# Input loading and buffer release in the `first_sums` phase, with separate semaphores for the two input streams

A Trainium2 kernel in raw Bass, reviewed for correctness before it was run.

## The reference

~~~python
import numpy as np
import jax
import jax.numpy as jnp
def _softmax(x, axis=-1):
    return jax.nn.softmax(x, axis=axis)
def _gelu(x):
    return jax.nn.gelu(x, approximate=True)
def _silu(x):
    return jax.nn.silu(x)
def _sigmoid(x):
    return jax.nn.sigmoid(x)
def _layernorm(x, axis=-1, eps=1e-05):
    m = jnp.mean(x, axis=axis, keepdims=True)
    v = jnp.var(x, axis=axis, keepdims=True)
    return (x - m) / jnp.sqrt(v + eps)
def _scatter_add(tgt, idx, src, axis=0):
    return tgt.at[idx].add(src)
def _segment_sum(src, seg, n):
    return jax.ops.segment_sum(src, seg, n)
kernel_name = 'mk_gnn_preln_d4_gnn_r8_b3effd'
def setup_inputs(seed: int=0):
    np.random.seed(seed)
    _w = jnp.asarray
    def _rec_inputs():
        import jax
        import jax.numpy as jnp
        _gk = jax.random.key(seed)
        x = -0.0005121 + 1.001 * jax.random.normal(jax.random.fold_in(_gk, 1), (12500, 32), jnp.float32)
        src = jax.random.randint(jax.random.fold_in(_gk, 2), (200000,), 0, 12500, jnp.int32)
        dst = jnp.minimum((12500 * jax.random.uniform(jax.random.fold_in(_gk, 3), (200000,)) ** 2.0).astype(jnp.int32), 99999)
        _o = jnp.argsort(dst, stable=True)
        src = src[_o]
        dst = dst[_o]
        edge_attr_10 = jax.random.uniform(jax.random.fold_in(_gk, 12), (200000, 10), jnp.float32, 0.0, 1)
        edge_attr_3 = 0.00109039 + 0.999626 * jax.random.normal(jax.random.fold_in(_gk, 13), (200000, 3), jnp.float32)
        edge_weight = jax.random.uniform(jax.random.fold_in(_gk, 15), (200000,), jnp.float32, 0.0, 0.999997)
        return (x, src, dst, edge_attr_10, edge_attr_3, edge_weight)
    x, src, dst, edge_attr_10, edge_attr_3, edge_weight = _rec_inputs()
    def _L0_gnn_setup():
        import jax, jax.numpy as jnp
        import numpy as np
        N_NODES = 12500
        N_EDGES = 200000
        DIM1 = 32
        LEAKY_SLOPE = 0.01
        key = jax.random.key(seed)
        k1, k2, k3, k4 = jax.random.split(key, 4)
        h = jax.random.normal(k1, (N_NODES, DIM1), dtype=jnp.float32)
        attn_w = jax.random.normal(k2, (2 * DIM1,), dtype=jnp.float32) * (1.0 / np.sqrt(2 * DIM1))
        src = jax.random.randint(k3, (N_EDGES,), 0, N_NODES, dtype=jnp.int32)
        dst = jax.random.randint(k4, (N_EDGES,), 0, N_NODES, dtype=jnp.int32)
        return {'h': h, 'attn_w': attn_w, 'src': src, 'dst': dst}
    _L0_gnn_all = _L0_gnn_setup()
    _L0_gnn_in = {k: v for k, v in _L0_gnn_all.items() if k in ('attn_w',)}
    del _L0_gnn_all
    def _L1_gnn_setup():
        import jax, jax.numpy as jnp
        import numpy as np
        N_NODES = 6250
        DEG = 16
        N_HEAD = 4
        F_IN = 32
        F_OUT = 32
        key = jax.random.key(seed)
        k_h, k_w, k_fw, k_fb = jax.random.split(key, 4)
        h = jax.random.normal(k_h, (N_NODES, F_IN), dtype=jnp.float32)
        src = jnp.repeat(jnp.arange(N_NODES, dtype=jnp.int64), DEG)
        offs = (jnp.arange(DEG, dtype=jnp.int64) + 1) * 97
        dst = (src.reshape(N_NODES, DEG) + offs[None, :]).reshape(-1) % N_NODES
        edge_index = jnp.stack([src, dst], axis=0)
        gain = 1.414
        bound_w = gain * np.sqrt(6.0 / (F_IN + F_OUT))
        w = jax.random.uniform(k_w, (N_HEAD, F_IN, F_OUT), jnp.float32, -bound_w, bound_w)
        bound_fc = np.sqrt(1.0 / (2 * F_OUT))
        fc_w = jax.random.uniform(k_fw, (1, 2 * F_OUT), jnp.float32, -bound_fc, bound_fc)
        fc_b = jax.random.uniform(k_fb, (1,), jnp.float32, -bound_fc, bound_fc)
        bias = jnp.zeros((F_OUT,), jnp.float32)
        return {'h': h, 'edge_index': edge_index, 'w': w, 'fc_w': fc_w, 'fc_b': fc_b, 'bias': bias}
    _L1_gnn_all = _L1_gnn_setup()
    _L1_gnn_in = {k: v for k, v in _L1_gnn_all.items() if k in ('w', 'fc_w', 'fc_b', 'bias')}
    del _L1_gnn_all
    def _L2_gnn_setup():
        import jax, jax.numpy as jnp
        import numpy as np
        MUL = 16
        MOUT = 8
        TANH_GAIN = 1.593
        INV_SQRT3 = 0.5773502691896258
        PW_S = 0.17677669529663687
        PW_V = 0.25
        def _w3j_121():
            s2, s6 = (2 ** 0.5, 6 ** 0.5)
            M = np.zeros((5, 3, 3))
            M[0, 0, 1] = M[0, 1, 0] = 1 / s2
            M[1, 1, 2] = M[1, 2, 1] = 1 / s2
            M[2] = np.diag([-1.0, -1.0, 2.0]) / s6
            M[3, 0, 2] = M[3, 2, 0] = 1 / s2
            M[4] = np.diag([1.0, -1.0, 0.0]) / s2
            return jnp.asarray(np.transpose(M, (1, 0, 2)) / 5 ** 0.5, jnp.float32)
        W3J121 = _w3j_121()
        def _sph(edge_vec):
            n = edge_vec / jnp.linalg.norm(edge_vec, axis=1, keepdims=True)
            x, y, z = (n[:, 0], n[:, 1], n[:, 2])
            y1 = 3.0 ** 0.5 * n
            s15 = 15.0 ** 0.5
            y2 = jnp.stack([s15 * x * y, s15 * y * z, 5.0 ** 0.5 / 2 * (3 * z * z - 1), s15 * x * z, s15 / 2 * (x * x - y * y)], axis=1)
            return (y1, y2)
        def _forward(x, edge_src, edge_dst, edge_vec, emb, norm, W1, W2):
            N, E = (x.shape[0], edge_src.shape[0])
            xs = jnp.concatenate([x[edge_src, :8], x[edge_dst, :8]], axis=1)
            xv = jnp.concatenate([x[edge_src, 8:].reshape(E, 8, 3), x[edge_dst, 8:].reshape(E, 8, 3)], axis=1)
            y1, y2 = _sph(edge_vec)
            h = 2.0 ** 0.5 * jax.nn.relu(emb @ W1 / 10.0 ** 0.5)
            w = (h @ W2 / 16.0 ** 0.5).reshape(E, 7, MUL, MOUT)
            wa_s, wb_s, wa_g, wb_g, wc, wd, we = [w[:, i] for i in range(7)]
            s_out = PW_S * (jnp.einsum('eu,euw->ew', xs, wa_s) + INV_SQRT3 * jnp.einsum('eui,ei,euw->ew', xv, y1, wb_s))
            g_out = PW_S * (jnp.einsum('eu,euw->ew', xs, wa_g) + INV_SQRT3 * jnp.einsum('eui,ei,euw->ew', xv, y1, wb_g))
            v_out = PW_V * (INV_SQRT3 * jnp.einsum('eu,ek,euw->ewk', xs, y1, wc) + INV_SQRT3 * jnp.einsum('eui,euw->ewi', xv, wd) + jnp.einsum('eui,ea,iak,euw->ewk', xv, y2, W3J121, we))
            s_act = TANH_GAIN * jnp.tanh(s_out)
            gates = TANH_GAIN * jnp.tanh(g_out)
            edge_ftr = jnp.concatenate([s_act, (gates[:, :, None] * v_out).reshape(E, 24)], axis=1) * norm[:, None]
            return jax.ops.segment_sum(edge_ftr, edge_dst, num_segments=N)
        key = jax.random.key(seed)
        ks = jax.random.split(key, 8)
        N, E = (6250, 37500)
        return {'x': jax.random.normal(ks[0], (N, 32), jnp.float32), 'edge_src': jax.random.randint(ks[1], (E,), 0, N), 'edge_dst': jax.random.randint(ks[2], (E,), 0, N), 'edge_vec': jax.random.normal(ks[3], (E, 3), jnp.float32), 'emb': jax.random.uniform(ks[4], (E, 10), jnp.float32), 'norm': jax.random.uniform(ks[5], (E,), jnp.float32), 'W1': jax.random.normal(ks[6], (10, 16), jnp.float32), 'W2': jax.random.normal(ks[7], (16, 896), jnp.float32)}
    _L2_gnn_all = _L2_gnn_setup()
    _L2_gnn_in = {k: v for k, v in _L2_gnn_all.items() if k in ('W1', 'W2')}
    del _L2_gnn_all
    def _L3_gnn_setup():
        import jax, jax.numpy as jnp
        import numpy as np
        N_NODES = 6250
        N_EDGES = 100000
        C_IN = 32
        C_OUT = 32
        BN_EPS = 1e-05
        def batch_norm(h, gamma, beta):
            mean = jnp.mean(h, axis=0)
            var = jnp.mean((h - mean) ** 2, axis=0)
            return (h - mean) * jax.lax.rsqrt(var + BN_EPS) * gamma + beta
        key = jax.random.key(seed)
        ks = jax.random.split(key, 8)
        x = jax.random.normal(ks[0], (N_NODES, C_IN), dtype=jnp.float32)
        edge_index = jax.random.randint(ks[1], (2, N_EDGES), 0, N_NODES, dtype=jnp.int64)
        s1 = 1.0 / np.sqrt(2 * C_IN)
        s2 = 1.0 / np.sqrt(C_OUT)
        W1 = jax.random.uniform(ks[2], (2 * C_IN, C_OUT), jnp.float32, -s1, s1)
        b1 = jax.random.uniform(ks[3], (C_OUT,), jnp.float32, -s1, s1)
        W2 = jax.random.uniform(ks[4], (C_OUT, C_OUT), jnp.float32, -s2, s2)
        b2 = jax.random.uniform(ks[5], (C_OUT,), jnp.float32, -s2, s2)
        gamma1 = jnp.ones((C_OUT,), jnp.float32)
        beta1 = jnp.zeros((C_OUT,), jnp.float32)
        gamma2 = jnp.ones((C_OUT,), jnp.float32)
        beta2 = jnp.zeros((C_OUT,), jnp.float32)
        return {'x': x, 'W1': W1, 'b1': b1, 'gamma1': gamma1, 'beta1': beta1, 'W2': W2, 'b2': b2, 'gamma2': gamma2, 'beta2': beta2, 'edge_index': edge_index}
    _L3_gnn_all = _L3_gnn_setup()
    _L3_gnn_in = {k: v for k, v in _L3_gnn_all.items() if k in ('W1', 'b1', 'gamma1', 'beta1', 'W2', 'b2', 'gamma2', 'beta2')}
    del _L3_gnn_all
    return {'x': x, 'src': src, 'dst': dst, 'edge_attr_10': edge_attr_10, 'edge_attr_3': edge_attr_3, 'edge_weight': edge_weight, 'L0_gnn_attn_w': _L0_gnn_in['attn_w'], 'L1_gnn_w': _L1_gnn_in['w'], 'L1_gnn_fc_w': _L1_gnn_in['fc_w'], 'L1_gnn_fc_b': _L1_gnn_in['fc_b'], 'L1_gnn_bias': _L1_gnn_in['bias'], 'L2_gnn_W1': _L2_gnn_in['W1'], 'L2_gnn_W2': _L2_gnn_in['W2'], 'L3_gnn_W1': _L3_gnn_in['W1'], 'L3_gnn_b1': _L3_gnn_in['b1'], 'L3_gnn_gamma1': _L3_gnn_in['gamma1'], 'L3_gnn_beta1': _L3_gnn_in['beta1'], 'L3_gnn_W2': _L3_gnn_in['W2'], 'L3_gnn_b2': _L3_gnn_in['b2'], 'L3_gnn_gamma2': _L3_gnn_in['gamma2'], 'L3_gnn_beta2': _L3_gnn_in['beta2']}
def reference(x, src, dst, edge_attr_10, edge_attr_3, edge_weight, L0_gnn_attn_w, L1_gnn_w, L1_gnn_fc_w, L1_gnn_fc_b, L1_gnn_bias, L2_gnn_W1, L2_gnn_W2, L3_gnn_W1, L3_gnn_b1, L3_gnn_gamma1, L3_gnn_beta1, L3_gnn_W2, L3_gnn_b2, L3_gnn_gamma2, L3_gnn_beta2):
    import jax
    import jax.numpy as jnp
    def _L0_gnn_ref(h, attn_w, src, dst):
        import jax, jax.numpy as jnp
        import numpy as np
        N_NODES = 12500
        N_EDGES = 200000
        DIM1 = 32
        LEAKY_SLOPE = 0.01
        N, d = h.shape
        s_src = h @ attn_w[:d]
        s_dst = h @ attn_w[d:]
        e = s_src[src] + s_dst[dst]
        e = jnp.where(e >= 0, e, LEAKY_SLOPE * e)
        m = jax.ops.segment_max(e, dst, num_segments=N)
        ex = jnp.exp(e - m[dst])
        denom = jax.ops.segment_sum(ex, dst, num_segments=N)
        alpha = ex / denom[dst]
        out = jax.ops.segment_sum(h[src] * alpha[:, None], dst, num_segments=N)
        return out
    def _L1_gnn_ref(h, edge_index, w, fc_w, fc_b, bias):
        import jax, jax.numpy as jnp
        import numpy as np
        N_NODES = 6250
        DEG = 16
        N_HEAD = 4
        F_IN = 32
        F_OUT = 32
        n_head, f_in, f_out = w.shape
        n = h.shape[0]
        src, dst = (edge_index[0], edge_index[1])
        hp = jnp.einsum('nf,hfo->hno', h, w)
        w_src = fc_w[0, :f_out]
        w_dst = fc_w[0, f_out:]
        a_src = jnp.einsum('hnf,f->hn', hp, w_src)
        a_dst = jnp.einsum('hnf,f->hn', hp, w_dst)
        e = a_src[:, src] + a_dst[:, dst] + fc_b[0]
        e = jax.nn.leaky_relu(e, negative_slope=0.2)
        seg_max = jax.ops.segment_max(e.T, src, num_segments=n)
        e = jnp.exp(e - seg_max.T[:, src])
        seg_sum = jax.ops.segment_sum(e.T, src, num_segments=n)
        att = e / seg_sum.T[:, src]
        msg = att[:, :, None] * hp[:, dst, :]
        agg = jax.vmap(lambda m: jax.ops.segment_sum(m, src, num_segments=n))(msg)
        out = agg.mean(axis=0) + bias
        return out
    def _L2_gnn_ref(x, edge_src, edge_dst, edge_vec, emb, norm, W1, W2):
        import jax, jax.numpy as jnp
        import numpy as np
        MUL = 16
        MOUT = 8
        TANH_GAIN = 1.593
        INV_SQRT3 = 0.5773502691896258
        PW_S = 0.17677669529663687
        PW_V = 0.25
        def _w3j_121():
            s2, s6 = (2 ** 0.5, 6 ** 0.5)
            M = np.zeros((5, 3, 3))
            M[0, 0, 1] = M[0, 1, 0] = 1 / s2
            M[1, 1, 2] = M[1, 2, 1] = 1 / s2
            M[2] = np.diag([-1.0, -1.0, 2.0]) / s6
            M[3, 0, 2] = M[3, 2, 0] = 1 / s2
            M[4] = np.diag([1.0, -1.0, 0.0]) / s2
            return jnp.asarray(np.transpose(M, (1, 0, 2)) / 5 ** 0.5, jnp.float32)
        W3J121 = _w3j_121()
        def _sph(edge_vec):
            n = edge_vec / jnp.linalg.norm(edge_vec, axis=1, keepdims=True)
            x, y, z = (n[:, 0], n[:, 1], n[:, 2])
            y1 = 3.0 ** 0.5 * n
            s15 = 15.0 ** 0.5
            y2 = jnp.stack([s15 * x * y, s15 * y * z, 5.0 ** 0.5 / 2 * (3 * z * z - 1), s15 * x * z, s15 / 2 * (x * x - y * y)], axis=1)
            return (y1, y2)
        def _forward(x, edge_src, edge_dst, edge_vec, emb, norm, W1, W2):
            N, E = (x.shape[0], edge_src.shape[0])
            xs = jnp.concatenate([x[edge_src, :8], x[edge_dst, :8]], axis=1)
            xv = jnp.concatenate([x[edge_src, 8:].reshape(E, 8, 3), x[edge_dst, 8:].reshape(E, 8, 3)], axis=1)
            y1, y2 = _sph(edge_vec)
            h = 2.0 ** 0.5 * jax.nn.relu(emb @ W1 / 10.0 ** 0.5)
            w = (h @ W2 / 16.0 ** 0.5).reshape(E, 7, MUL, MOUT)
            wa_s, wb_s, wa_g, wb_g, wc, wd, we = [w[:, i] for i in range(7)]
            s_out = PW_S * (jnp.einsum('eu,euw->ew', xs, wa_s) + INV_SQRT3 * jnp.einsum('eui,ei,euw->ew', xv, y1, wb_s))
            g_out = PW_S * (jnp.einsum('eu,euw->ew', xs, wa_g) + INV_SQRT3 * jnp.einsum('eui,ei,euw->ew', xv, y1, wb_g))
            v_out = PW_V * (INV_SQRT3 * jnp.einsum('eu,ek,euw->ewk', xs, y1, wc) + INV_SQRT3 * jnp.einsum('eui,euw->ewi', xv, wd) + jnp.einsum('eui,ea,iak,euw->ewk', xv, y2, W3J121, we))
            s_act = TANH_GAIN * jnp.tanh(s_out)
            gates = TANH_GAIN * jnp.tanh(g_out)
            edge_ftr = jnp.concatenate([s_act, (gates[:, :, None] * v_out).reshape(E, 24)], axis=1) * norm[:, None]
            return jax.ops.segment_sum(edge_ftr, edge_dst, num_segments=N)
        return _forward(x, edge_src, edge_dst, edge_vec, emb, norm, W1, W2)
    def _L3_gnn_ref(x, W1, b1, gamma1, beta1, W2, b2, gamma2, beta2, edge_index):
        import jax, jax.numpy as jnp
        import numpy as np
        N_NODES = 6250
        N_EDGES = 100000
        C_IN = 32
        C_OUT = 32
        BN_EPS = 1e-05
        def batch_norm(h, gamma, beta):
            mean = jnp.mean(h, axis=0)
            var = jnp.mean((h - mean) ** 2, axis=0)
            return (h - mean) * jax.lax.rsqrt(var + BN_EPS) * gamma + beta
        row, col = (edge_index[0], edge_index[1])
        ef = jnp.concatenate([x[row], x[col]], axis=-1)
        h = jax.nn.relu(batch_norm(ef @ W1 + b1, gamma1, beta1))
        h = jax.nn.relu(batch_norm(h @ W2 + b2, gamma2, beta2))
        out = jax.ops.segment_sum(h, row, num_segments=x.shape[0])
        return out
    edge_index = jnp.stack([src, dst])
    h = jnp.maximum(_layernorm(x, axis=-1), 0.0)
    x = x + _L0_gnn_ref(h, L0_gnn_attn_w, src, dst)
    h = jnp.maximum(_layernorm(x, axis=-1), 0.0)
    x = x + _L1_gnn_ref(h, edge_index, L1_gnn_w, L1_gnn_fc_w, L1_gnn_fc_b, L1_gnn_bias)
    h = jnp.maximum(_layernorm(x, axis=-1), 0.0)
    x = x + _L2_gnn_ref(h, src, dst, edge_attr_3, edge_attr_10, edge_weight, L2_gnn_W1, L2_gnn_W2)
    h = jnp.maximum(_layernorm(x, axis=-1), 0.0)
    x = x + _L3_gnn_ref(h, L3_gnn_W1, L3_gnn_b1, L3_gnn_gamma1, L3_gnn_beta1, L3_gnn_W2, L3_gnn_b2, L3_gnn_gamma2, L3_gnn_beta2, edge_index)
    return x
_drawn_inputs = setup_inputs
def setup_inputs(seed=0):
    import zlib
    import numpy as np
    out = dict(_drawn_inputs(seed))
    spreads = {'L1_gnn_bias': (0.0, 0.1),
     'L3_gnn_gamma1': (1.0, 0.2),
     'L3_gnn_beta1': (0.0, 0.1),
     'L3_gnn_gamma2': (1.0, 0.2),
     'L3_gnn_beta2': (0.0, 0.1)}
    factors = {'L0_gnn_attn_w': 4.259, 'L3_gnn_b1': 8.0, 'L3_gnn_b2': 8.0}
    for name, (base, spread) in spreads.items():
        noise = np.random.default_rng([zlib.crc32(name.encode()), seed]).standard_normal(out[name].shape)
        drawn = base * np.exp(spread * noise) if base else spread * noise
        out[name] = jnp.asarray(drawn.astype(out[name].dtype))
    for name, factor in factors.items():
        out[name] = (out[name] * factor).astype(out[name].dtype)
    return out
~~~

## The kernel before

This version passed the check below.

Parts that the change does not touch are left out, as marked.

~~~python
import math
from contextlib import ExitStack
import concourse.bass as bass
from concourse import mybir
ALU = mybir.AluOpType
ACT = mybir.ActivationFunctionType
AX = mybir.AxisListType
F32 = mybir.dt.float32
BF16 = mybir.dt.bfloat16
I32 = mybir.dt.int32
P = 128
N, E, D = 12500, 200000, 32
EC = 1568
EP = P * EC
NPAD = EP - E
NC_ = 98
NN = P * NC_
NB = -(-NC_ // 4)
HI = NN // P
SG = 28
STAGES = EC // SG
RT = 16
NEG = -3.0e38
HEADS = 4
LN_EPS = 1e-5
# ... lines 26 to 29 left out
class Phase:
# ... lines 31 to 35 left out
    def sb(self, name, shape, dt=F32):
        return self.stack.enter_context(self.nc.sbuf_tensor(f"{self.name}_{name}", shape, dt))
    def ps(self, name, shape, dt=F32):
        return self.stack.enter_context(self.nc.psum_tensor(f"{self.name}_{name}", shape, dt))
    def sem(self, name):
        s = self.nc.alloc_semaphore(f"{self.name}_{name}")
# ... lines 42 to 65 left out
def setup(nc, K):
    with phase(nc, "setup") as ph:
# ... lines 68 to 70 left out
        with nc.Block() as block:
# ... lines 72 to 78 left out
            def _(g):
# ... lines 80 to 83 left out
                g.wait_ge(s_sel, 4)
                g.affine_select(out=K.ident[:], in_=K.ident[:], compare_op=ALU.not_equal, fill=1.0,
                                base=0, pattern=[[-1, P]], channel_multiplier=1).then_inc(s_sel, 1)
                g.affine_select(out=K.tri[:], in_=K.tri[:], compare_op=ALU.is_gt, fill=0.0,
                                base=0, pattern=[[-1, P]], channel_multiplier=1).then_inc(s_sel, 1)
                g.tensor_copy(K.pcol[:], K.pcol_i[:]).then_inc(s_sel, 1)
# ... lines 90 to 93 left out
            def _(sp):
                n = 0
                def copy(dst, src):
                    nonlocal n
                    sp.dma_start(dst, src).then_inc(s_copy, 16)
                    n += 16
                copy(K.src[0:E].rearrange("(a b) -> a b", a=64), K.in_src.rearrange("(a b) -> a b", a=64))
                copy(K.dst[0:E].rearrange("(a b) -> a b", a=64), K.in_dst.rearrange("(a b) -> a b", a=64))
                copy(K.emb[0:E * 10].rearrange("(a b) -> a b", a=128), K.in_emb.rearrange("e w -> (e w)").rearrange("(a b) -> a b", a=128))
# ... lines 103 to 105 left out
                c = NPAD // 64
                copy(K.src[E:EP].rearrange("(a b) -> a b", a=64), padi[:])
                copy(K.dst[E:EP].rearrange("(a b) -> a b", a=64), padi[:])
                copy(K.emb[E * 10:EP * 10].rearrange("(a b) -> a b", a=64), padf[:])
# ... lines 110 to 113 left out
            def _(act):
                act.wait_ge(s_const, 4)
                n = 0
                rows = N // NC_
                xf = K.in_x.rearrange("n d -> (n d)")
                for a, b in ((0, 112), (112, rows)):
                    act.dma_start(K.X[a:b, :], xf[a * NC_ * D:b * NC_ * D].rearrange("(p f) -> p f", p=b - a)).then_inc(s_x, 16)
                    n += 16
                left = (N - rows * NC_) * D
                act.dma_start(K.X[rows:rows + 1, 0:left], xf[rows * NC_ * D:N * D].rearrange("(p f) -> p f", p=1)).then_inc(s_x, 16)
                act.wait_ge(s_x, n + 16)
def load_keys(nc, K):
    with phase(nc, "keys") as ph:
# ... lines 127 to 136 left out
        with nc.Block() as block:
            @block.sync
            def _(sp):
                sp.dma_start(ki[:, 0, :], K.src.rearrange("(p c) -> p c", p=P)).then_inc(s_in, 16)
                sp.dma_start(ki[:, 1, :], K.dst.rearrange("(p c) -> p c", p=P)).then_inc(s_in, 16)
                sp.wait_ge(s_m, 1)
# ... lines 143 to 190 left out
class Histogram:
# ... lines 192 to 206 left out
    def vector_start(self, v):
        S = self
# ... lines 209 to 214 left out
    def vector_rows(self, v):
        S = self
# ... lines 217 to 231 left out
    def tensor_start(self, pe):
        S = self
        pe.wait_ge(S.s_zero, 1)
        pe.matmul(S.cnt[:], S.end_sb[:, 0:HI], S.end_sb[:], start=True, stop=False, skip_group_check=True)
    def count(self, pe, k, j):
        S = self
        return pe.matmul(S.cnt[:], S.oh_hi[k][:, j, :], S.oh_lo[k][:, j, :], start=False, stop=False, skip_group_check=True)
    def tensor_rows(self, pe):
        S = self
# ... lines 241 to 246 left out
    def tensor_end(self, pe):
        S = self
# ... lines 249 to 251 left out
    def store(self, q):
        S = self
# ... lines 254 to 257 left out
class Ranks:
    def __init__(self, nc, K, ph, hist, other):
# ... lines 260 to 269 left out
        self.look = [ph.ps(f"rk_look{k}", [P, P]) for k in range(2)]
        names = ("oh", "used", "rows", "rows_used")
        self.s_oh, self.s_used, self.s_rows, self.s_rows_used = ([ph.sem(f"rk_{x}{k}") for k in range(2)] for x in names)
        self.s_run, self.s_copied, self.s_look, self.s_read, self.s_own, self.s_junk = (
            ph.sem(f"rk_{x}") for x in ("run", "copied", "look", "read", "own", "junk"))
    def vector(self, v):
        S, K = self, self.K
# ... lines 277 to 281 left out
        X = S.other
# ... lines 283 to 332 left out
    def tensor(self, pe):
        S, K = self, self.K
        X = S.other
# ... lines 336 to 356 left out
class Gather:
    def __init__(self, nc, K, ph, table, width, idx):
        self.nc, self.K, self.ph, self.table, self.width, self.idx = nc, K, ph, table, width, idx
        self.ix = [ph.sb(f"g_ix{k}", [P, SG], I32) for k in range(2)]
        self.st = [ph.sb(f"g_st{k}", [P, SG, width]) for k in range(2)]
        names = ("ix_in", "rows", "out", "free")
        self.s_ix, self.s_rows, self.s_out, self.s_free = ([ph.sem(f"g_{x}{k}") for k in range(2)] for x in names)
    def gpsimd(self, g):
        S = self
        with g.Fori(0, STAGES // 2) as i:
            for k in range(2):
                g.wait_ge(S.s_ix[k], 16 * i + 16)
                g.wait_ge(S.s_free[k], i + 1)
                g.nop(nofuse=True)
                for j in range(SG):
# ... lines 372 to 375 left out
def store_gathered(G, sp, out, attn):
    w = G.width
    for k in range(2):
        G.load_index(sp, k, k)
        sp.sem_inc(G.s_free[k], 1)
    def turn(i, last):
        for k in range(2):
# ... lines 383 to 391 left out
            if not last:
                sp.sem_inc(G.s_free[k], 1)
    with sp.Fori(0, STAGES // 2 - 1) as i:
        turn(i, False)
    turn(STAGES // 2 - 1, True)
def sort_and_gather(nc, K):
    with phase(nc, "sort") as ph:
        G = Gather(nc, K, ph, K.table0, 33, K.src)
# ... lines 400 to 402 left out
        ZW = 6272
        zero = ph.sb("zero", [P, ZW])
        s_z, s_zero = ph.sem("z"), ph.sem("zeroed")
        with nc.Block() as block:
            @block.gpsimd
# ... lines 408 to 413 left out
            def _(v):
                v.memset(zero[:], 0.0).then_inc(s_z, 1)
                hs.vector_start(v)
                hs.vector_rows(v)
# ... lines 418 to 430 left out
            def _(act):
                act.wait_ge(s_z, 1)
                k = 0
                for arr in K.zeroed:
# ... lines 435 to 445 left out
def rank_rows_and_counts(rk, act):
    S = rk
# ... lines 448 to 466 left out
def layernorm(v, act, ph, K, sems):
# ... lines 468 to 470 left out
    X = K.X[:].rearrange("p (c d) -> p c d", d=D)
    H = K.H[:, 0:NC_, :]
# ... lines 473 to 490 left out
def table0(nc, K):
    with phase(nc, "t0") as ph:
# ... lines 493 to 498 left out
        with nc.Block() as block:
# ... lines 500 to 506 left out
            def _(v):
# ... lines 508 to 510 left out
                H = K.H[:, 0:NC_, :]
# ... lines 512 to 556 left out
def carries(nc, K, O):
    with phase(nc, f"ca_{O.name}") as ph:
# ... lines 559 to 563 left out
        with nc.Block() as block:
# ... lines 565 to 583 left out
            def _(pe):
                pe.wait_ge(s_wide, 1)
                pe.transpose(pt[:], wide[:], K.ident[:]).then_inc(s_t, 1)
def mend_and_read(nc, K, name, O, rows, W, ends, op, out):
    pieces = [(a, min(a + 64, W)) for a in range(0, W, 64)]
    with phase(nc, name) as ph:
# ... lines 590 to 595 left out
        with nc.Block() as block:
# ... lines 597 to 622 left out
            def _(g):
                g.indirect_dma_start(row[:], None, rows, bass.IndirectOffsetOnAxis(ap=O.mend_i[:], axis=0)).then_inc(s_row, 16)
                g.wait_ge(s_mended, 1)
                g.indirect_dma_start(rows, bass.IndirectOffsetOnAxis(ap=O.mend_i[:], axis=0), row[:], None).then_inc(s_back, 16)
                g.wait_ge(s_back, 16)
                for c in range(NC_):
                    g.indirect_dma_start(out[:, c, :], None, rows,
                                         bass.IndirectOffsetOnAxis(ap=O.last_i[:, c:c + 1], axis=0)).then_inc(s_out, 16)
                g.wait_ge(s_out, 16 * NC_)
def put_starts(nc, K, name, O, tile, W, fill, table, init):
    with phase(nc, name) as ph:
        s_put, s_tab, s_init = ph.sem("put"), ph.sem("tab"), ph.sem("init")
        with nc.Block() as block:
# ... lines 636 to 640 left out
            def _(g):
                for c in range(NC_):
                    g.indirect_dma_start(fill, bass.IndirectOffsetOnAxis(ap=O.fill_i[:, c:c + 1], axis=0),
                                         tile[:, c, :], None).then_inc(s_put, 16)
                g.wait_ge(s_tab, 16)
                g.indirect_dma_start(init, None, table, bass.IndirectOffsetOnAxis(ap=O.first_i[:], axis=0)).then_inc(s_init, 16)
                g.wait_ge(s_put, 16 * NC_)
                g.wait_ge(s_init, 16)
def max_scan(nc, K, name, O, vals, rows, W, ends):
    with phase(nc, name) as ph:
        neg = ph.sb("neg", [P, EC])
        m = ph.sb("m", [P, EC, W])
        s_own, s_m, s_out = ph.sem("own"), ph.sem("m"), ph.sem("out")
        with nc.Block() as block:
# ... lines 655 to 664 left out
            def _(sp):
                sp.wait_ge(s_m, 1)
                sp.dma_start(rows[0:EP, :].rearrange("(p c) w -> p (c w)", p=P), m[:].rearrange("p c w -> p (c w)")).then_inc(s_out, 16)
                sp.wait_ge(s_out, 16)
def bound(nc, K, name, b, top, out, W, slope):
# ... lines 670 to 680 left out
def exponentials(nc, K, name, O, vals, fill, init, W, slope, ex):
    HC = EC // 2
    with phase(nc, name) as ph:
# ... lines 684 to 687 left out
        with nc.Block() as block:
            @block.sync
            def _(sp):
                for half in range(2):
                    if half:
                        sp.wait_ge(s_f, 1)
                    sp.dma_start(f[:].rearrange("p c w -> p (c w)"),
                                 fill[0:EP, :].rearrange("(p c) w -> p (c w)", p=P)[:, half * HC * 2 * W:(half + 1) * HC * 2 * W]).then_inc(s_in, 16)
            @block.vector
            def _(v):
# ... lines 698 to 725 left out
def weighted_sums(nc, K, name, O, rows, Win, ex, W, out, CH):
    WO = W * (D + 1)
    with phase(nc, name) as ph:
        inp = [ph.sb(f"in{k}", [P, CH, Win]) for k in range(2)]
        acc = [ph.sb(f"acc{k}", [P, CH, WO]) for k in range(2)]
        state = ph.sb("state", [P, WO])
        s_in, s_used, s_terms, s_acc, s_out, s_free = (
            [ph.sem(f"{x}{k}") for k in range(2)] for x in ("in", "used", "terms", "acc", "out", "free"))
        s_own = ph.sem("own")
        pairs = EC // CH // 2
        with nc.Block() as block:
            @block.sync
            def _(sp):
                with sp.Fori(0, pairs) as i:
                    for k in range(2):
                        sp.wait_ge(s_used[k], i + 1)
                        sp.dma_start(inp[k][:].rearrange("p c w -> p (c w)"),
                                     rows.rearrange("(p c) -> p c", p=P)[:, bass.ds((i * 2 + k) * (CH * Win), CH * Win)]).then_inc(s_in[k], 16)
            @block.gpsimd
            def _(g):
                for k in range(2):
                    g.sem_inc(s_used[k], 1)
                with g.Fori(0, pairs) as i:
                    for k in range(2):
                        col = (i * 2 + k) * CH
                        g.wait_ge(s_in[k], 16 * i + 16)
                        g.wait_ge(s_free[k], i + 1)
                        for h in range(W):
                            x = ex[:, h, bass.ds(col, CH)]
# ... lines 755 to 777 left out
            def _(act):
                for k in range(2):
                    act.sem_inc(s_free[k], 1)
                with act.Fori(0, pairs) as i:
                    for k in range(2):
# ... lines 783 to 785 left out
                        act.wait_ge(s_out[k], 16 * i + 16)
                        act.sem_inc(s_free[k], 1)
def permute(nc, K, name, O, fill, init, W, WO, out):
    with phase(nc, name) as ph:
        inp = [ph.sb(f"in{k}", [P, SG, W]) for k in range(2)]
        buf = [ph.sb(f"buf{k}", [P, SG, WO]) for k in range(2)]
        ix = [ph.sb(f"ix{k}", [P, SG], I32) for k in range(2)]
        s_in, s_used, s_buf, s_put, s_free = ([ph.sem(f"{x}{k}") for k in range(2)] for x in ("in", "used", "buf", "put", "free"))
        s_own = ph.sem("own")
        pairs = STAGES // 2
        keyed = WO > W
        with nc.Block() as block:
            @block.sync
            def _(sp):
                with sp.Fori(0, pairs) as i:
                    for k in range(2):
                        t = i * 2 + k
                        sp.wait_ge(s_used[k], i + 1)
                        sp.wait_ge(s_free[k], i + 1)
                        sp.dma_start(inp[k][:].rearrange("p c w -> p (c w)"),
                                     fill[0:EP, :].rearrange("(p c) w -> p (c w)", p=P)[:, bass.ds(t * (SG * W), SG * W)]).then_inc(s_in[k], 16)
                        sp.dma_start(ix[k][:], K.pos_i.rearrange("(p c) -> p c", p=P)[:, bass.ds(t * SG, SG)]).then_inc(s_in[k], 16)
            @block.vector
# ... lines 809 to 838 left out
            def _(act):
                for k in range(2):
                    act.sem_inc(s_free[k], 1)
                with act.Fori(0, pairs) as i:
                    for k in range(2):
                        act.wait_ge(s_put[k], (16 * SG) * i + 16 * SG)
                        act.sem_inc(s_free[k], 1)
def store_pos(nc, K):
    with phase(nc, "pos") as ph:
# ... lines 848 to 858 left out
def unpack(nc, K, rows, W, vals):
    CH = 196
    with phase(nc, "unpack") as ph:
# ... lines 862 to 867 left out
        with nc.Block() as block:
            @block.sync
            def _(sp):
                with sp.Fori(0, pairs) as i:
                    for k in range(2):
                        sp.wait_ge(s_a[k], i + 1)
                        sp.wait_ge(s_v[k], i + 1)
                        sp.dma_start(inp[k][:].rearrange("p c w -> p (c w)"),
                                     rows.rearrange("(p c) w -> p (c w)", p=P)[:, bass.ds((i * 2 + k) * (CH * W), CH * W)]).then_inc(s_in[k], 16)
                sp.wait_ge(s_key, 1)
                sp.dma_start(prev[1:P, :], key[0:P - 1, EC - 1:EC]).then_inc(s_prev, 16)
# ... lines 879 to 907 left out
MUL, MOUT, KH = 16, 8, 16
KD = 10
FW = 96
NOUT = 48
WA = NOUT * KD
WB = NOUT * KH
BANK = 512
AHEAD = 4
TANH_GAIN = 1.593
INV_SQRT3 = 0.5773502691896258
PW_S, PW_V = 0.17677669529663687, 0.25
def edge_weights(nc, K, wall):
    c0 = math.sqrt(2.0) / math.sqrt(10.0) / 4.0
    r32 = math.sqrt(1.5)
    with phase(nc, "wall") as ph:
# ... lines 923 to 926 left out
        cc = ph.sb("cc", [32, 1])
        s_z, s_in, s_own, s_done, s_out = (ph.sem(x) for x in ("z", "in", "own", "done", "out"))
        W2 = K.in_W2.rearrange("k (i u w) -> i u k w", i=7, u=MUL)
        with nc.Block() as block:
            @block.sync
            def _(sp):
# ... lines 933 to 935 left out
                for r in range(3):
                    for n, i in enumerate((5, 6)):
                        sp.dma_start(b[16 * r:16 * r + 16, n, :, :], W2[i]).then_inc(s_in, 16)
                sp.wait_ge(s_z, 1)
                sp.wait_ge(s_done, 1)
                for k0, k1, c in ((0, KD, 0), (KD, KH, WA)):
# ... lines 942 to 949 left out
            def _(v):
                st = Steps(v, s_own)
                v.memset(wall[:], 0.0).then_inc(s_z, 1)
                st.step(v.memset(cc[:], r32 * PW_V * c0))
                st.step(v.memset(cc[0:16, :], PW_V * c0))
# ... lines 955 to 987 left out
def edge_network(nc, K, O, table, fill, init, wall, n, gain, out):
    with phase(nc, "net") as ph:
        G = Gather(nc, K, ph, table, D, K.src)
        hd = [ph.sb(f"hd{k}", [P, SG, D]) for k in range(2)]
        F = [ph.sb(f"F{k}", [P, SG, FW]) for k in range(2)]
# ... lines 993 to 1002 left out
        pf = [b[0:FW, BANK - P:BANK] for b in pB]
        names = ("in", "xs", "cp", "emb", "F", "Fused", "res", "out", "free")
        s_in, s_xs, s_cp, s_emb, s_F, s_Fu, s_res, s_out, s_free = ([ph.sem(f"{x}{k}") for k in range(2)] for x in names)
        (s_own, s_tr, s_fT, s_P, s_B, s_h, s_pr, s_pa, s_red, s_tanh_in, s_tanh, s_z) = (
            ph.sem(x) for x in ("own", "tr", "fT", "P", "B", "h", "pr", "pa", "red", "tanh_in", "tanh", "z"))
        pairs = STAGES // 2
        per = 2 * SG
        PAIRS = SG // 2
# ... lines 1011 to 1015 left out
        with nc.Block() as block:
# ... lines 1017 to 1020 left out
            def _(sp):
                def load_rows(i, k):
                    t = i * 2 + k
                    sp.wait_ge(s_cp[k], i + 1)
                    sp.dma_start(hd[k][:].rearrange("p c w -> p (c w)"),
                                 fill[0:EP, :].rearrange("(p c) w -> p (c w)", p=P)[:, bass.ds(t * (SG * D), SG * D)]).then_inc(s_in[k], 16)
                    G.load_index(sp, k, t)
                    sp.sem_inc(G.s_free[k], 1)
                def load_emb(i, k):
                    sp.wait_ge(s_Fu[k], i + 1)
                    sp.dma_start(F[k][:, :, 80:90],
                                 K.emb.rearrange("(p c w) -> p c w", p=P, w=10)[:, bass.ds((i * 2 + k) * SG, SG), :]).then_inc(s_emb[k], 16)
                def store(i, k):
# ... lines 1034 to 1036 left out
                    sp.wait_ge(s_out[k], 16 * i + 16)
                    sp.sem_inc(s_free[k], 1)
                def turn(i, first=False, left=3):
                    if left > 1:
# ... lines 1041 to 1048 left out
                    if left > 1:
                        load_emb(i + 1, 1)
                sp.wait_ge(s_z, 1)
                for k in range(2):
                    load_rows(0, k)
# ... lines 1054 to 1062 left out
            def _(v):
# ... lines 1064 to 1066 left out
                st.step(v.tensor_copy(last[:], init))
                v.sem_inc(s_z, 1)
                st.step(v.memset(res[1][:, SG - 1, :], 0.0))
                def hold(i, k, c0, c1):
# ... lines 1071 to 1103 left out
                def outputs(i, k, part):
# ... lines 1105 to 1116 left out
                    elif part == 2:
                        v.wait_ge(s_tanh, t + 1)
                        v.wait_ge(s_free[k], i + 1)
                        st.did(v.tensor_tensor(res[k][:, :, 0:8], ok[:, :, 0:8], gg, ALU.mult))
                        st.did(v.tensor_tensor(ok[:, :, 8:16], ok[:, :, 8:16], gg, ALU.mult))
# ... lines 1122 to 1210 left out
            def _(act):
                act.sem_inc(s_fT, 2)
                act.sem_inc(s_red, 2)
                for k in range(2):
                    act.sem_inc(s_free[k], 1)
                    act.sem_inc(s_cp[k], 1)
                def place(i, k, part):
# ... lines 1218 to 1229 left out
                        if part == 7:
                            ins.then_inc(s_cp[k], 1)
                def copy_features(q, j):
                    act.wait_ge(s_tr, q + 1)
                    act.copy(fT[j % 2][:], pf[j % AHEAD]).then_inc(s_fT, 1)
                def squash(i, k):
                    act.wait_ge(s_tanh_in, i * 2 + k + 1)
                    act.activation(o[k][:, :, 0:16], o[k][:, :, 0:16], ACT.Tanh).then_inc(s_tanh, 1)
                def turn(i, k, less, more):
                    for j in range(SG):
                        a, c, b = j % AHEAD, j % 2, j // 2 % 2
                        q = i * per + k * SG + j
                        if j + 1 < SG or more:
                            copy_features(q + 1, j + 1)
                        act.wait_ge(s_B, q + 1)
                        act.wait_ge(s_pr, q + 1)
                        act.activation(hk[a][:], pB[a][:, WB - WA:WB - WA + KH], ACT.Relu).then_inc(s_h, 1)
                        act.wait_ge(s_h, q + 1)
                        act.wait_ge(s_red, i * SG + k * PAIRS + j // 2 + 1)
                        for u in range(KD, KH):
                            ins = act.activation(pr[b][:, c, :, u], pB[a][:, 0:WB - WA].rearrange("p (o k) -> p o k", k=KH - KD)[:, :, u - KD],
                                                 ACT.Copy, scale=hk[a][:, u:u + 1])
                        ins.then_inc(s_pa, 1)
                        if more and 11 <= j < 19:
                            place(*following(i, k), j - 11)
                        if less and j == 4:
                            squash(*prior(i, k))
                for part in range(8):
                    place(0, 0, part)
                copy_features(0, 0)
                turn(0, 0, False, True)
                turn(0, 1, True, True)
                with act.Fori(0, pairs - 2) as i:
                    turn(i + 1, 0, True, True)
                    turn(i + 1, 1, True, True)
                turn(pairs - 1, 0, True, True)
                turn(pairs - 1, 1, True, False)
                squash(pairs - 1, 1)
BN_EPS = 1e-5
CB = 112
def first_sums(nc, K, O, fill, init, rows, out, stats):
    CH = CB
    with phase(nc, "z") as ph:
        a = [ph.sb(f"a{k}", [P, CH, D]) for k in range(2)]
        b = [ph.sb(f"b{k}", [P, CH, D]) for k in range(2)]
        sq = ph.sb("sq", [P, CH, D])
        last = ph.sb("last", [P, D])
        one = ph.sb("one", [P, 1])
        zz = ph.sb("zz", [P, 448])
        p1, p2 = ph.ps("p1", [1, 448]), ph.ps("p2", [1, 448])
        s_in, s_z, s_out, s_free = ([ph.sem(f"{x}{k}") for k in range(2)] for x in ("in", "z", "out", "free"))
        s_own, s_sq, s_pe, s_one, s_fin = (ph.sem(x) for x in ("own", "sq", "pe", "one", "fin"))
        pairs = EC // CH // 2
        with nc.Block() as block:
            @block.sync
            def _(sp):
                with sp.Fori(0, pairs) as i:
                    for k in range(2):
                        t = i * 2 + k
                        sp.wait_ge(s_free[k], i + 1)
                        for x, src in ((a, fill[0:EP, :]), (b, rows)):
                            sp.dma_start(x[k][:].rearrange("p c w -> p (c w)"),
                                         src.rearrange("(p c) w -> p (c w)", p=P)[:, bass.ds(t * (CH * D), CH * D)]).then_inc(s_in[k], 16)
            @block.vector
            def _(v):
                st = Steps(v, s_own)
                st.did(v.memset(one[:], 1.0))
                st.did(v.memset(zz[:], 0.0))
                st.step(v.tensor_copy(last[:], init))
                v.sem_inc(s_one, 1)
                with v.Fori(0, pairs) as i:
                    st.loop(i, 2 * (D + 2))
                    for k in range(2):
                        col = (i * 2 + k) * CH
                        v.wait_ge(s_in[k], 32 * i + 32)
                        for c in range(D):
                            st.did(v.tensor_tensor_scan(a[k][:, :, c], O.keep[:, bass.ds(col, CH)], a[k][:, :, c],
                                                        last[:, c:c + 1], ALU.mult, ALU.add))
                        st.settle()
                        st.did(v.tensor_copy(last[:], a[k][:, CH - 1, :]))
                        st.step(v.tensor_tensor(b[k][:], a[k][:], b[k][:], ALU.add))
                        v.sem_inc(s_z[k], 1)
                    st.end_loop(pairs)
                v.wait_ge(s_fin, 1)
                st.did(v.tensor_copy(stats[:, 0, :], p1[:]))
                st.did(v.tensor_copy(stats[:, 1, :], p2[:]))
                st.settle()
            @block.scalar
            def _(act):
                for k in range(2):
                    act.sem_inc(s_free[k], 1)
                act.sem_inc(s_pe, 1)
                with act.Fori(0, pairs) as i:
                    for k in range(2):
                        t = i * 2 + k
                        act.wait_ge(s_z[k], i + 1)
                        act.dma_start(out.rearrange("(p c) w -> p (c w)", p=P)[:, bass.ds(t * (CH * D), CH * D)],
                                      b[k][:].rearrange("p c w -> p (c w)")).then_inc(s_out[k], 16)
                        act.wait_ge(s_pe, t + 1)
                        act.activation(sq[:], b[k][:], ACT.Square).then_inc(s_sq, 1)
                        act.wait_ge(s_pe, t + 2)
                        act.wait_ge(s_out[k], 16 * i + 16)
                        act.sem_inc(s_free[k], 1)
            @block.tensor
            def _(pe):
                pe.wait_ge(s_one, 1)
                pe.matmul(p1[:], one[:], zz[:], start=True, stop=False, skip_group_check=True)
                pe.matmul(p2[:], one[:], zz[:], start=True, stop=False, skip_group_check=True)
                with pe.Fori(0, pairs) as i:
                    for k in range(2):
                        t = i * 2 + k
                        pe.wait_ge(s_z[k], i + 1)
                        bf, sf = b[k][:].rearrange("p c w -> p (c w)"), sq[:].rearrange("p c w -> p (c w)")
                        for m in range(CH * D // 448):
                            pe.matmul(p1[:], one[:], bf[:, 448 * m:448 * m + 448], start=False, stop=False, skip_group_check=True)
                        pe.wait_ge(s_sq, t + 1)
                        for m in range(CH * D // 448):
                            mm = pe.matmul(p2[:], one[:], sf[:, 448 * m:448 * m + 448], start=False, stop=False, skip_group_check=True)
                        mm.then_inc(s_pe, 1)
                pe.matmul(p1[:], one[:], zz[:], start=False, stop=True, skip_group_check=True)
                pe.matmul(p2[:], one[:], zz[:], start=False, stop=True, skip_group_check=True).then_inc(s_fin, 1)
def bn_coefficients(v, st, s_a, s_b, total, total_sq, pad, gamma, beta, scale, shift, t, eps):
    st.step(v.tensor_tensor(t, pad, pad, ALU.mult))
    st.step(v.scalar_tensor_tensor(out=total, in0=pad, scalar=-float(NPAD), in1=total, op0=ALU.mult, op1=ALU.add))
    st.step(v.scalar_tensor_tensor(out=total_sq, in0=t, scalar=-float(NPAD), in1=total_sq, op0=ALU.mult, op1=ALU.add))
    st.did(v.tensor_scalar(total, total, 1.0 / E, None, ALU.mult))
    st.step(v.tensor_scalar(total_sq, total_sq, 1.0 / E, None, ALU.mult))
    st.step(v.tensor_tensor(t, total, total, ALU.mult))
    st.step(v.tensor_tensor(t, total_sq, t, ALU.subtract))
    st.step(v.tensor_scalar(t, t, 0.0, None, ALU.max))
    v.sem_inc(s_a, 1)
    v.wait_ge(s_b, 1)
    st.step(v.reciprocal(t, t))
# ... lines 1363 to 1401 left out
def second_product(nc, K, z, coef, out, sums):
    G7, NCH = CB // 16, EC // CB
    with phase(nc, "y") as ph:
# ... lines 1405 to 1412 left out
        py = [ph.ps(f"py{k}", [P, 512]) for k in range(2)]
        s_in, s_used, s_y, s_out, s_free = ([ph.sem(f"{x}{k}") for k in range(2)] for x in ("in", "used", "y", "out", "free"))
        s_z, s_w, s_t, s_r, s_p, s_e, s_q, s_own, s_sum = (ph.sem(x) for x in ("z", "w", "t", "r", "p", "e", "q", "own", "sum"))
        pairs = NCH // 2
        with nc.Block() as block:
            @block.sync
            def _(sp):
                sp.wait_ge(s_z, 1)
                for c in range(4):
                    sp.dma_start(m2[c * D:(c + 1) * D, c * D:(c + 1) * D], K.in_M2).then_inc(s_w, 16)
# ... lines 1423 to 1472 left out
            def _(v):
                st = Steps(v, s_own)
                v.memset(m2[:], 0.0).then_inc(s_z, 1)
                v.sem_inc(s_e, 2)
                v.sem_inc(s_q, 2)
                v.wait_ge(s_w, 128)
                with v.Fori(0, pairs) as i:
                    st.loop(i, 2 + 2)
                    for k in range(2):
                        v.wait_ge(s_free[k], i + 1)
                        for g in range(G7):
                            n = i * (2 * G7) + k * G7 + g
# ... lines 1485 to 1494 left out
            def _(g_):
                for k in range(2):
                    g_.sem_inc(s_free[k], 1)
                with g_.Fori(0, pairs) as i:
                    for k in range(2):
# ... lines 1500 to 1503 left out
                        g_.wait_ge(s_out[k], 16 * i + 16)
                        g_.sem_inc(s_free[k], 1)
def norm2(nc, K, sums, yT, coef):
    NCH, G7 = EC // CB, CB // 16
# ... lines 1508 to 1545 left out
def last_sums(nc, K, O, yT, coef, out):
    G7, NCH = CB // 16, EC // CB
    with phase(nc, "r") as ph:
        yi = [ph.sb(f"yi{k}", [P, 28 * P]) for k in range(2)]
        acc = [ph.sb(f"acc{k}", [P, CB, D]) for k in range(2)]
        pt = [ph.ps(f"pt{k}", [P, 512]) for k in range(2)]
        s_in, s_used, s_r, s_acc, s_out, s_free = ([ph.sem(f"{x}{k}") for k in range(2)] for x in ("in", "used", "r", "acc", "out", "free"))
        s_t, s_c, s_own = ph.sem("t"), ph.sem("c"), ph.sem("own")
        pairs = NCH // 2
        with nc.Block() as block:
# ... lines 1556 to 1584 left out
            def _(v):
# ... lines 1586 to 1588 left out
                with v.Fori(0, pairs) as i:
                    st.loop(i, 2 * D)
                    for k in range(2):
                        v.wait_ge(s_free[k], i + 1)
                        af = acc[k][:].rearrange("p c w -> p (c w)")
                        for g in range(G7):
# ... lines 1595 to 1605 left out
            def _(g_):
                for k in range(2):
                    g_.sem_inc(s_free[k], 1)
                with g_.Fori(0, pairs) as i:
                    for k in range(2):
# ... lines 1611 to 1614 left out
                        g_.wait_ge(s_out[k], 16 * i + 16)
                        g_.sem_inc(s_free[k], 1)
def safe_reciprocal(v, st, O, den, out, W):
    has = O.has[:].unsqueeze(2).to_broadcast([P, NC_, W])
# ... lines 1619 to 1623 left out
class BlockProduct:
# ... lines 1625 to 1630 left out
    def tensor(self, pe):
        S = self
        H = S.K.H[:].rearrange("p c d -> p (c d)")
# ... lines 1634 to 1643 left out
    def scalar(self, act):
        S = self
# ... lines 1646 to 1650 left out
    def vector(self, v):
        S = self
# ... lines 1653 to 1657 left out
def node1(nc, K, R):
    with phase(nc, "n1") as ph:
# ... lines 1660 to 1663 left out
        V = ph.sb("V", [P, 2, HEADS])
# ... lines 1665 to 1672 left out
        with nc.Block() as block:
# ... lines 1674 to 1680 left out
            def _(v):
# ... lines 1682 to 1692 left out
                X = K.X[:].rearrange("p (c d) -> p c d", d=D)
# ... lines 1694 to 1708 left out
def node2(nc, K, R):
    with phase(nc, "n2") as ph:
# ... lines 1711 to 1720 left out
        with nc.Block() as block:
# ... lines 1722 to 1726 left out
            def _(v):
# ... lines 1728 to 1734 left out
                X = K.X[:].rearrange("p (c d) -> p c d", d=D)
# ... lines 1736 to 1771 left out
def add_sums(v, st, K, O, R):
    X = K.X[:].rearrange("p (c d) -> p c d", d=D)
    st.step(v.tensor_tensor(R, R, O.has[:].unsqueeze(2).to_broadcast([P, NC_, D]), ALU.mult))
    st.step(v.tensor_tensor(X, X, R, ALU.add))
def node3(nc, K, R):
    with phase(nc, "n3") as ph:
        b1 = ph.sb("b1", [P, D])
        wide = ph.sb("wide", [P, 4 * 2 * D])
        s_w, s_h, s_wide, s_z = ph.sem("w"), ph.sem("h"), ph.sem("wide"), ph.sem("z")
        sems = ph.sem("own"), ph.sem("var"), ph.sem("std")
        vec, sca = layernorm(None, None, ph, K, sems)
# ... lines 1783 to 1787 left out
        with nc.Block() as block:
            @block.sync
            def _(sp):
                sp.wait_ge(s_z, 1)
                for c in range(4):
                    for s in range(2):
# ... lines 1794 to 1797 left out
            def _(v):
                st = Steps(v, sems[0])
                v.memset(wide[:], 0.0).then_inc(s_z, 1)
                add_sums(v, st, K, K.o_d, R)
                vec(v, st)
# ... lines 1803 to 1815 left out
def finish(nc, K, R):
    with phase(nc, "fin") as ph:
        s_own, s_x, s_out = ph.sem("own"), ph.sem("x"), ph.sem("out")
        with nc.Block() as block:
# ... lines 1820 to 1825 left out
            def _(sp):
                sp.wait_ge(s_x, 1)
                rows = N // NC_
                of = K.out.rearrange("n d -> (n d)")
                for a, b in ((0, 112), (112, rows)):
                    sp.dma_start(of[a * NC_ * D:b * NC_ * D].rearrange("(p f) -> p f", p=b - a), K.X[a:b, :]).then_inc(s_out, 16)
                sp.dma_start(of[rows * NC_ * D:N * D].rearrange("(p f) -> p f", p=1),
                             K.X[rows:rows + 1, 0:(N - rows * NC_) * D]).then_inc(s_out, 16)
                sp.wait_ge(s_out, 48)
def program(nc, args, out, stop=99):
    K = Kit()
# ... lines 1837 to 1839 left out
    def dram(name, shape, dt=F32):
        return nc.dram_tensor(name, shape, dt).ap()
    K.src, K.dst = dram("src_pad", (EP,), I32), dram("dst_pad", (EP,), I32)
    K.emb, K.vec, K.nrm = dram("emb_pad", (EP * 10,)), dram("vec_pad", (EP * 3,)), dram("nrm_pad", (EP,))
    K.key_rows, K.hi_rows = dram("key_rows", (EP,)), dram("hi_rows", (EP,), BF16)
# ... lines 1845 to 1848 left out
    with ExitStack() as res:
        def sb(name, shape, dt=F32):
            return res.enter_context(nc.sbuf_tensor(name, shape, dt))
# ... lines 1852 to 1876 left out
        with ExitStack() as lay:
            def lsb(name, shape, dt=F32):
                return lay.enter_context(nc.sbuf_tensor(name, shape, dt))
            K.a0 = lsb("a0", [P, EC])
            with ExitStack() as srt:
                def ssb(name, shape, dt=F32):
                    return srt.enter_context(nc.sbuf_tensor(name, shape, dt))
# ... lines 1884 to 1902 left out
            with ExitStack() as two:
                K.t1 = two.enter_context(nc.sbuf_tensor("t1", [P, NC_, D + HEADS], F32))
# ... lines 1905 to 1909 left out
        with ExitStack() as lay:
            def lsb(name, shape, dt=F32):
                return lay.enter_context(nc.sbuf_tensor(name, shape, dt))
# ... lines 1913 to 1915 left out
            with ExitStack() as two:
                top = two.enter_context(nc.sbuf_tensor("l1_top", [P, NC_, HEADS], F32))
                f8 = two.enter_context(nc.sbuf_tensor("l1_f8", [P, NC_, 2 * HEADS], F32))
# ... lines 1919 to 1924 left out
        with ExitStack() as lay:
            R = lay.enter_context(nc.sbuf_tensor("l1_R", [P, NC_, 33 * HEADS], F32))
# ... lines 1927 to 1930 left out
        with ExitStack() as lay:
            def lsb(name, shape, dt=F32):
                return lay.enter_context(nc.sbuf_tensor(name, shape, dt))
# ... lines 1934 to 1938 left out
        with ExitStack() as lay:
            def lsb(name, shape, dt=F32):
                return lay.enter_context(nc.sbuf_tensor(name, shape, dt))
            R = lsb("l2_R", [P, NC_, D])
# ... lines 1943 to 1950 left out
        with ExitStack() as lay:
            def lsb(name, shape, dt=F32):
                return lay.enter_context(nc.sbuf_tensor(name, shape, dt))
# ... lines 1954 to 1959 left out
            R = lsb("l3_R", [P, NC_, D])
# ... lines 1961 to 1963 left out
_INS = ["x", "src", "dst", "edge_attr_10", "edge_attr_3", "edge_weight", "L0_gnn_attn_w", "L1_gnn_w", "L1_gnn_fc_w",
        "L1_gnn_fc_b", "L1_gnn_bias", "L2_gnn_W1", "L2_gnn_W2", "L3_gnn_W1", "L3_gnn_b1", "L3_gnn_gamma1",
        "L3_gnn_beta1", "L3_gnn_W2", "L3_gnn_b2", "L3_gnn_gamma2", "L3_gnn_beta2"]
def kernel(**inputs):
# ... lines 1968 to 1973 left out
    for name in _INS:
        a = _np.ascontiguousarray(inputs[name])
        arrays[f"in_{name}_dram"] = a
        args.append(nc.dram_tensor(f"in_{name}_dram", a.shape, _mybir.dt.from_np(a.dtype), kind="ExternalInput").ap())
    out = nc.dram_tensor("out_0_dram", (N, D), F32, kind="ExternalOutput").ap()
# ... lines 1979 to 1982 left out
~~~

## The change

The phase scans one gathered stream `a`, adds it to a second stream `b`, stores the sum and accumulates column totals and squares on the tensor engine. The change gives each stream its own arrival semaphore, so the scans can begin once `a` has landed. It also lets the sync engine refill `a[k]` as soon as the vector engine has added it into `b[k]`. The refill of `b[k]` still waits for the store and the matmuls.

~~~diff
--- before.py
+++ after.py
@@ -1276,19 +1276,20 @@
         last = ph.sb("last", [P, D])
         one = ph.sb("one", [P, 1])
         zz = ph.sb("zz", [P, 448])
         p1, p2 = ph.ps("p1", [1, 448]), ph.ps("p2", [1, 448])
-        s_in, s_z, s_out, s_free = ([ph.sem(f"{x}{k}") for k in range(2)] for x in ("in", "z", "out", "free"))
+        s_in_a, s_in_b, s_z, s_out, s_free, s_added = (
+            [ph.sem(f"{x}{k}") for k in range(2)] for x in ("in_a", "in_b", "z", "out", "free", "added"))
         s_own, s_sq, s_pe, s_one, s_fin = (ph.sem(x) for x in ("own", "sq", "pe", "one", "fin"))
         pairs = EC // CH // 2
         with nc.Block() as block:
             @block.sync
             def _(sp):
                 with sp.Fori(0, pairs) as i:
                     for k in range(2):
                         t = i * 2 + k
-                        sp.wait_ge(s_free[k], i + 1)
-                        for x, src in ((a, fill[0:EP, :]), (b, rows)):
+                        for x, src, s_freed, s_in in ((a, fill[0:EP, :], s_added, s_in_a), (b, rows, s_free, s_in_b)):
+                            sp.wait_ge(s_freed[k], i + 1)
                             sp.dma_start(x[k][:].rearrange("p c w -> p (c w)"),
                                          src.rearrange("(p c) w -> p (c w)", p=P)[:, bass.ds(t * (CH * D), CH * D)]).then_inc(s_in[k], 16)
             @block.vector
             def _(v):
@@ -1296,20 +1297,24 @@
                 st.did(v.memset(one[:], 1.0))
                 st.did(v.memset(zz[:], 0.0))
                 st.step(v.tensor_copy(last[:], init))
                 v.sem_inc(s_one, 1)
+                for k in range(2):
+                    v.sem_inc(s_added[k], 1)
                 with v.Fori(0, pairs) as i:
                     st.loop(i, 2 * (D + 2))
                     for k in range(2):
                         col = (i * 2 + k) * CH
-                        v.wait_ge(s_in[k], 32 * i + 32)
+                        v.wait_ge(s_in_a[k], 16 * i + 16)
                         for c in range(D):
                             st.did(v.tensor_tensor_scan(a[k][:, :, c], O.keep[:, bass.ds(col, CH)], a[k][:, :, c],
                                                         last[:, c:c + 1], ALU.mult, ALU.add))
                         st.settle()
+                        v.wait_ge(s_in_b[k], 16 * i + 16)
                         st.did(v.tensor_copy(last[:], a[k][:, CH - 1, :]))
                         st.step(v.tensor_tensor(b[k][:], a[k][:], b[k][:], ALU.add))
                         v.sem_inc(s_z[k], 1)
+                        v.sem_inc(s_added[k], 1)
                     st.end_loop(pairs)
                 v.wait_ge(s_fin, 1)
                 st.did(v.tensor_copy(stats[:, 0, :], p1[:]))
                 st.did(v.tensor_copy(stats[:, 1, :], p2[:]))
~~~

## The check

The check is the build for the chip, then a run in the instruction-level simulator with its race detector on. The run must end, and the outputs must be finite and agree with the reference within bounds. The ways it can end:

A. it passes
B. a data race: two accesses to the same memory (SBUF, PSUM or DRAM) that nothing orders, a PSUM bank conflict among them
C. a semaphore race: a wait that different increments can meet, or an increment or clear that is not ordered with a wait and can change what the wait sees
D. deadlock or hang: instructions wait on each other for ever, whether the build finds the cycle, the simulator stops, or the run times out
E. NaN or inf turns up in an output or on the way
F. wrong values: finite, but they differ from the reference by more than the check allows
G. a read of memory that was never written or still holds another tile's data, or an access out of bounds
H. the build refuses the kernel: no space, an operand or instruction that the hardware rules do not allow, or a check of the builder such as low-precision accumulation
I. the chip stops the program with an error

## The review, before the run

**Reuse of `a[k]` (highest risk).** The old guard on the refill was `s_free[k]`; the new one is `s_added[k]`.

The readers and writers of `a[k]` are the load, the 32 in-place scans, the copy into `last`, and the add. All but the load run on the vector engine. The scalar engine stores and squares only `b[k]`, and the tensor engine reads `b[k]` and `sq`, so nothing reads `a[k]` after the add.

The add is issued with `st.step(...)`, and `v.sem_inc(s_added[k], 1)` comes after it. The same form already published `b[k]` through `s_z[k]` in the passing version, so `step` must wait for completion. Its count on `s_own` includes the preceding `st.did(v.tensor_copy(last[:], ...))`. Both reads of `a[k]` are therefore finished before the release.

**Reuse of `b[k]`.** The refill still waits for `s_free[k] >= i + 1`. The scalar engine raises that after `s_pe >= t + 2` and `s_out[k] >= 16 * i + 16`, so the matmuls, the square and the store are done. The add writes `b[k]` only after `v.wait_ge(s_in_b[k], 16 * i + 16)`, and the scans before that wait do not touch `b`.

**Counts.** `pairs` is 1568 / 112 / 2 = 7.
- `s_added[k]` starts at 1 and gains 1 per trip. The sync engine needs 1 to 7, and the final value is 8.
- `s_free[k]` follows the same pattern, as before.
- `s_in_a[k]` and `s_in_b[k]` each receive 16 per trip, and the waits are 16, 32, ..., 112.

**Can another increment meet a wait?** The load of `a[k]` for trip i+1 needs `s_added[k] >= i + 2`. That value is posted after the vector engine has passed its trip-i wait on `s_in_a[k]`. The load of `b[k]` for trip i+1 needs `s_free[k]`, which follows `s_z[k]`, which follows the trip-i wait on `s_in_b[k]`.

Each arrival semaphore therefore has one transfer in flight. This also meets the one-semaphore-per-in-flight-slot advice on the Trainium skill page "DMA: Bandwidth & Descriptors". `s_added` has one incrementing engine and one waiting engine, in lockstep.

**Deadlock.** The sync order is a0, b0, a1, b1, a0', b0', and so on. The wait for b0' can hold back a1'. It depends only on chunk 0 passing through the scalar and tensor engines, and those need only `s_z[0]` and, posted before it, `s_one` from the vector engine. The vector engine can finish chunk 1 from a1 and b1, already issued. There is no cycle. At the start, the first `a` load waits for the vector preamble, which needs nothing from sync.

**Steps accounting.** `st.loop(i, 2 * (D + 2))` expects 68 steps per trip. There are still 32 scans, one copy and one add for each k. The inserted waits and `sem_inc` calls do not count.

**DRAM overlap.** A load of chunk t+2 of `fill` can now overlap the store of chunk t. Loads of chunk t+1 could already overlap that store. The slices cover different column ranges of the same `(p c) w` layout, so even an aliased `out` would not conflict chunk against chunk.

**`last` carry.** It is copied after `st.settle()`, and the next chunk's scans come after the `step` on the add. This order is unchanged.

**Resources and Python.** The phase now has 17 semaphores instead of 13; `edge_network` uses more. The generator unpacks six lists into six names. The loop variable `s_in` is local to the sync function, and no other block still uses the old name. Consecutive register-valued vector waits already occur in `outputs`.

**Numerics, PSUM and initial reads.** The operations, their order, the shapes and the matmul flags are the same. Full tiles are loaded before they are read.

The place that deserves the least trust is the early `s_added[k]` release, because it rests on `step` covering the earlier `did`, and `Steps` is not shown. Its existing uses support that reading.

Chances: A 94%, B 2%, C 1%, D 1%, E 0.3%, F 0.7%, G 0.3%, H 0.5%, I 0.2%.

Forecast: A

## The result

The version passed the check.

## Why

**Refill of `a[k]`.** The load used to wait for `s_free[k]`, which follows the store, the square and the matmuls. It now waits for `s_added[k]`. That is enough because, apart from the load, only vector instructions touch `a[k]`: the 32 scans, the copy into `last`, and the add. The scalar and tensor engines use `b[k]` and `sq`.

The release stands after `st.step(v.tensor_tensor(b[k][:], a[k][:], b[k][:], ALU.add))`, next to `v.sem_inc(s_z[k], 1)`. The earlier passing version already relied on that `step` to make `b[k]` ready for the scalar and tensor engines.

Two slips would have broken it (neither run). A release between the scans and the add would let the sync engine overwrite `a[k]` while the add still reads it. With `did` in place of `step`, `v.sem_inc(s_added[k], 1)` would, as `Steps` is read here, no longer have a completion wait in front of it. The Trainium skill's page "PSUM — Partial Sum Buffer" says that an increment on a trailing nop only shows that earlier work was dispatched.

**Two arrival semaphores.** Each load adds 16 to its own semaphore, and the waits `16 * i + 16` run from 16 to 112 over `pairs` = 7 trips. The next load on `s_in_a[k]` needs `s_added[k] >= i + 2`, posted after the trip-i wait has passed. So one transfer per semaphore is in flight.

Had both loads kept one semaphore and the scans begun at half of its trip count, increments from the `b` load could have filled the count for `a`. The skill's page "DMA: Bandwidth & Descriptors" describes this for two transfers on one semaphore. Had the old `32 * i + 32` stayed on `s_in_a[k]`, trip 0 would have waited for 32 while only 16 could come, because the next load needs a release that stands later in the vector code. Neither variant was run.

**`b[k]`.** The scans do not read it, so `v.wait_ge(s_in_b[k], 16 * i + 16)` may stand after them, but it must precede the add. Its refill keeps the old guard `s_free[k]`, which follows `s_pe >= t + 2` and `s_out[k] >= 16 * i + 16`. Releasing `b` through `s_added` as well would have let the load overwrite data that the store, square and matmuls still read (not run).

**Start and order of waits.** In sync code the first wait is on `s_added[0]`, for 1. In vector code the preamble posts that value before the loop, whose first wait is on `s_in_a[0]`. Without the preamble increments, sync would wait for a release that stands behind the vector's wait on the load (not run). Later, a sync wait on `s_free[0]` can hold back the next `a[1]`. It needs the chunk now in `b[0]`, and the chunks before it, to pass through the vector, scalar and tensor engines, and the loads of all of these were issued beforehand.

**Values.** The arithmetic, its order and the matmul flags are unchanged. `st.loop(i, 2 * (D + 2))` still matches 2 × (32 + 1 + 1) = 68 steps.

**What the evidence does not settle.** The pass shows that the whole arrangement holds in the simulator. No run leaves out a single wait, so none shows which guards are needed. The body of `Steps` is not printed, so its completion wait is inferred from its use and from the passes. Nothing shown says whether the phase became faster.

## On a chip

The simulator pass says nothing about the chip's real transfer times, and whether the earlier refill of `a[k]` saves time there is not shown. By the printed code, and with `Steps` read as above, the order does not depend on timing: each arrival wait asks for the full 16 of a single transfer, and each release in the loop follows a completion wait. No chip run is shown.

## The review in hindsight

The forecast was right. The deciding step was listing every user of `a[k]` and finding that "nothing reads `a[k]` after the add", then noting that "The same form already published `b[k]` through `s_z[k]` in the passing version". The earlier release needs the completion of the add, which the earlier passing code already depended on through `s_z[k]`, and of the copy into `last` before it, which the next chunk's scans already depended on.

The count of one transfer in flight per arrival semaphore closed the second doubt, since the first wait now asks for `a` alone. The deadlock paragraph also followed the real sync order, in which the wait for the next `b[0]` comes before the next `a[1]`, instead of treating the two streams as independent.

The review named the unseen `Steps` as the weakest link and said why its uses support the reading. No real flaw appears in the argument.

## What to carry to other kernels

When a buffer's release is moved earlier, list every engine that touches that buffer and check that the new release follows the completion, not merely the issue, of every access to the old contents. When one arrival semaphore is split so that work can begin on the first transfer, give each transfer in flight that is waited for separately its own semaphore and recompute every wait from the increments that now reach it. Check too that each new release semaphore receives its starting value from an increment that does not itself stand behind the transfer which that value releases, and that buffers with further readers keep their old guard.
